# A change to a kernel

A Trainium2 kernel in raw Bass for eight cores. Each change is traced through the code before it is run; then its result is given, and at the end why.

## The inputs

The reference program's inputs, by name, type and shape, before any split over the cores:

~~~text
x: float32 [16, 256, 512]
ctx_2048: float32 [16, 256, 512]
mask_SxS2_bc0: bool [256, 256]
mask_BxS2_bk0: bool [16, 256]
L0_attn_Wqkv_w: float32 [576, 512]
L0_attn_Wqkv_b: float32 [576]
L0_attn_out_w: float32 [512, 512]
L0_attn_out_b: float32 [512]
L0_xattn_Wq: float32 [512, 512]
L0_xattn_bq: float32 [512]
L0_xattn_Wk: float32 [128, 512]
L0_xattn_bk: float32 [128]
L0_xattn_Wv: float32 [128, 512]
L0_xattn_bv: float32 [128]
L0_xattn_Wo: float32 [512, 512]
L0_xattn_bo: float32 [512]
L0_ffn_W0: float32 [2048, 512]
L0_ffn_bias0: float32 [2048]
L0_ffn_W1: float32 [512, 2048]
L0_ffn_bias1: float32 [512]
~~~

## The kernel

This version passes the check below. Parts that the changes do not touch are left out, as marked.

~~~python
from contextlib import ExitStack
import concourse.bass as bass
from concourse import mybir
ALU = mybir.AluOpType
ACT = mybir.ActivationFunctionType
AX = mybir.AxisListType
F32 = mybir.dt.float32
F32R = mybir.dt.float32r
BF16 = mybir.dt.bfloat16
F16 = mybir.dt.float16
U32 = mybir.dt.uint32
U8 = mybir.dt.uint8
I32 = mybir.dt.int32
CORES = 8
B = 16 // CORES
P = 128
D = 512
DC = D // P
S = 256
NT = S // P
# ... lines 21 to 23 left out
TT = TOK // P
BIG = 1e30
# ... lines 26 to 38 stand in the diff
        self.HD = head_dim
        self.NB = P // head_dim
        self.NH = self.NB * DC
# ... lines 42 to 47 stand in the diff
            width = P * (qt + 1) if causal else S
            n = 512 // width
# ... lines 50 to 52 left out
        for qt in range(NT):
            key_tiles = range(qt + 1) if causal else range(NT)
            for half in range(halves):
                blocks = [halves * j + half for j in range(4)]
                for kt in key_tiles:
                    first, last = (half, kt) == (0, 0), (half, kt) == (halves - 1, key_tiles[-1])
                    self.groups.append((qt, half, blocks, kt, first, last))
# ... lines 60 to 130 stand in the diff
shift_turn S0.0, max_unit S0.6-7, v_project S1, max_unit S0.8-9, q_project S1.0, max_unit S0.10, score_unit S0.0, max_unit S0.11,
score_unit S0.1-2, v_turn S1, shift_turn S0.1, score_unit S0.3, q_project S1.1, values_group S0.0, score_unit S0.4-7, max_unit S1.0,
# ... lines 133 to 158 left out
    for step in text.replace("\n", " ").split(","):
# ... lines 160 to 173 left out
def build(nc, a, out):
    SELF, CROSS = Attention("self", 32, True), Attention("cross", 16, False)
    with ExitStack() as es:
        def sb(stack, name, shape, dt):
            return stack.enter_context(nc.sbuf_tensor(name, shape, dt))
        def pb(stack, name, shape, dt=F32):
            return stack.enter_context(nc.psum_tensor(name, shape, dt))
        def sem(name):
            return es.enter_context(nc.semaphore(name))
        ident = sb(es, "ident", [P, P], F32)
# ... lines 184 to 194 stand in the diff
        with ExitStack() as early:
            probs = sb(early, "probs", [P, 2, 4, 512], F32)
# ... lines 197 to 200 left out
        recip = sb(es, "recip", [P, 512], F32)
        inverses = sb(es, "inverses", [P, 2, 16], F32)
        heads = sb(es, "heads", [P, 512], F32)
# ... lines 204 to 210 stand in the diff
        padc_words = sb(es, "padc_words", [P, B * NT // 4], U32)
        padc_f = sb(es, "padc_f", [P, B * NT], F32)
        bias0 = sb(es, "bias0", [P, FC], F32)
        for A in (SELF, CROSS):
# ... lines 215 to 226 left out
        CROSS.mask_q0 = sb(es, "cross_mask_q0", [P, NT, S], BF16)
        CROSS.mask_k0 = sb(es, "cross_mask_k0", [P, NT, S], BF16)
# ... lines 229 to 237 stand in the diff
            SELF.wkv = [sb(early, f"self_wkv{n}", [P, DC, P + SELF.VD], F32R) for n in range(2)]
# ... lines 239 to 246 left out
        operands = 8 * D + 8 * (P + SELF.VD) + 8 * (P + CROSS.VD) + 8 * DC * S + CROSS.NB * S
# ... lines 248 to 260 stand in the diff
            proj = [pb(early, f"proj{n}", [P, 512]) for n in range(2)]
# ... lines 262 to 264 left out
            sums_ps = pb(early, "sums_ps", [P, 512])
        even_ps, odd_ps = heads_ps, sums_ps
# ... lines 267 to 273 stand in the diff
            A.shift_rows = nc.dram_tensor(f"{A.name}_shift_rows", [B, NT, A.NH, P], F32, kind="Internal").ap()
            A.w = {k: a[f"{A.name}_{k}"] for k in ("wq", "wkv", "wo", "bq", "bk", "bv", "bo")}
        x_loaded = [[sem(f"x_loaded{m}{t}") for t in range(NT)] for m in range(B)]
        self_biases_in, cross_biases_in, masks_in, ffn_biases_in = (
            sem("self_biases_in"), sem("cross_biases_in"), sem("masks_in"), sem("ffn_biases_in"))
# ... lines 279 to 292 stand in the diff
            A.k_lo, A.kb_ready, A.v_ready, A.v_done, A.v_use_ready = (sem(f"{A.name}_{n}") for n in (
# ... lines 294 to 300 left out
            A.q_spilled, A.k_stacked = ([sem(f"{A.name}_{n}{m}") for m in range(B)] for n in ("q_spilled", "k_stacked"))
# ... lines 302 to 308 stand in the diff
        def score_bank(A, m, u):
# ... lines 310 to 324 left out
        SELF.wkv_chunk, SELF.wq_chunk, CROSS.wkv_chunk, SELF.wo_chunk, CROSS.wq_chunk, CROSS.wo_chunk = 0, 2, 3, 6, 9, 11
# ... lines 326 to 358 left out
        def _(sp):
# ... lines 360 to 387 left out
            def spill_q(A, m):
                sp.wait_ge(A.q_lo, DC * (m + 1))
                for part in range(2):
                    for t in range(NT):
                        sp.dma_start(A.q_rows[m, part, t], q_parts[m][part][:, :, t * P:(t + 1) * P].bitcast(F32)).then_inc(A.q_spilled[m], 16)
# ... lines 393 to 401 stand in the diff
            def spill_k(A, m):
                sp.wait_ge(A.k_lo, m + 1)
                for part in range(2):
                    sp.dma_start(A.k_rows[m, part], A.k_parts[part][:, :].bitcast(F32)).then_inc(k_spilled[m], 16)
# ... lines 406 to 412 stand in the diff
                    sp.dma_start(A.k_stack[m][row * A.HD:(row + 1) * A.HD, :, :].bitcast(F32), of).then_inc(A.k_stacked[m], 16)
# ... lines 414 to 448 stand in the diff
                sp.wait_ge(out_ready[t % 2], t // 2 + 1)
                sp.dma_start(out[t // NT, t % NT * P:(t % NT + 1) * P, :], x_keep[:, t // NT, t % NT, :]).then_inc(stored, 16)
            sp.wait_ge(stored, 16 * TT)
        @block.gpsimd
        def _(pool):
# ... lines 454 to 469 left out
            pool.affine_select(out=SELF.mask_q0[:, :, :], in_=SELF.mask_q0[:, :, :], compare_op=ALU.is_ge, fill=-BIG, base=0,
# ... lines 471 to 482 stand in the diff
                pool.tensor_tensor(low, staged(n), high.bitcast(F32), ALU.subtract).then_inc(split_lo_pool, 1)
            def bias_residual(A, m, t):
                if m == 0 and t == 0:
# ... lines 486 to 505 stand in the diff
                pool.wait_ge(padf_set, m + 1)
                pool.tensor_tensor(mask_q[m][:, :, :], CROSS.mask_q0[:, :, :], spread(pad_f[:, :], NT), ALU.add).then_inc(mask_q_ready, 1)
            def k_spread(A, m):
                pool.wait_ge(A.k_hi, m + 1)
                if m:
                    pool.wait_ge(A.max_ready, A.NU * m)
                else:
# ... lines 513 to 519 stand in the diff
                pool.wait_ge(e_ready, t + 1)
                pool.tensor_tensor(x_keep[:, t // NT, t % NT, :], x_keep[:, t // NT, t % NT, :], e16[:, t, :], ALU.add).then_inc(out_ready[0], 1)
        @block.scalar
        def _(act):
# ... lines 524 to 571 left out
            def exponential(A, m, u):
                place = probs_group[0] % 2
# ... lines 574 to 580 stand in the diff
                act.activation(probs[:, place, u % 4, :], score_bank(A, m, u)[1][:, :], ACT.Exp, bias=pad, scale=A.scale).then_inc(A.exp_done, 1)
# ... lines 582 to 606 stand in the diff
                    act.wait_ge(A.o_ready, NT * m + t)
# ... lines 608 to 610 left out
            def ffn_turned(t):
# ... lines 612 to 614 left out
            def gelu(n):
                f, t0, t1 = FFN_STEPS[n]
                cols = slice(t0 * P, t1 * P)
# ... lines 618 to 621 left out
                if n >= 2:
# ... lines 623 to 629 stand in the diff
        def _(dve):
            def split_low(n):
                high, low = chunks[n][1]
                dve.wait_ge(split_hi, n + 1)
                dve.tensor_tensor(low, staged(n), high.bitcast(F32), ALU.subtract).then_inc(split_lo_dve, 1)
# ... lines 635 to 691 stand in the diff
                                  xt[m][0][:, :, t * P:(t + 1) * P].bitcast(F32), ALU.subtract).then_inc(A.xt_lo, 1)
            def q_low(A, m, half):
# ... lines 694 to 736 left out
            def shifts(A, m, t):
                dve.wait_ge(A.max_done, A.NU * m + A.max_units_of_tile[t])
                if m:
# ... lines 740 to 774 stand in the diff
                                  ht[0][:, :, :].rearrange("p c q -> p (c q)").bitcast(F32), ALU.subtract).then_inc(A.ht_lo, 1)
            def add_residual(A, m, t):
# ... lines 777 to 779 left out
            def hidden(n):
                f, t0, t1 = FFN_STEPS[n]
                cols = slice(t0 * P, t1 * P)
                if n == 0:
                    dve.wait_ge(CROSS.pv_done, CROSS.NG * B)
                dve.wait_ge(gelu_done, n + 1)
# ... lines 786 to 794 stand in the diff
            dve.wait_ge(ffn_biases_in, 32)
# ... lines 796 to 802 left out
        def _(pe):
# ... lines 804 to 888 left out
            def score_unit(A, m, u):
                qt, half, blocks, kt, first, last = A.groups[u // 4]
# ... lines 891 to 901 stand in the diff
                    pe.wait_ge(A.shift_stacked[m][qt], 16)
# ... lines 903 to 909 stand in the diff
                mm.then_inc(A.score_ready, 1)
                freed[name] = (A.exp_done, A.NU * m + u + 1)
            groups = [0]
            def values_group(A, m, k):
                qt, half, blocks, kt, first, last = A.groups[k]
                pe.wait_ge(A.exp_done, A.NU * m + 4 * (k + 1))
                if k == 0:
                    pe.wait_ge(A.v_use_ready, (1 if A.causal else 2) * (m + 1))
# ... lines 918 to 924 stand in the diff
                    products = ((even_ps, odd_ps)[half], lambda g: A.v_use[m][:, kt, g, :]),
                    first, last = kt == 0, kt == NT - 1
                for out_ps, w_of in products:
                    for j, g in enumerate(blocks):
                        mm = pe.matmul(out_ps[32 * j:32 * j + 32, :], w_of(g), probs[:, groups[0] % 2, j, :],
# ... lines 930 to 1014 left out
    cores = []
    for c in range(CORES):
        own = {n: v[B * c:B * (c + 1)] for n, v in split.items()}
# ... lines 1018 to 1025 left out
~~~

## The check

Each version is built for the chip and then run in the instruction-level simulator with its race detector on. The run must end, and the outputs must be finite and agree with the reference within bounds. A version can fail by a data race, a semaphore race, a deadlock, NaN or inf, wrong values, a read of memory that it has not written, or a refusal by the build. The simulator fills memory that was never written with NaN and refuses most reads of bytes that still belong to an earlier tile.

## Change 1, to the kernel above

~~~diff
--- before.py
+++ after.py
@@ -26,13 +26,12 @@
 SHIFT_MAX = 1e29
 FLOOR = 3e38
 EPS = 1e-5
-SHIFT_ROW = 96
-STACK = 97
 SPLIT_CHUNKS = FC // 4 * 3
 FFN_STEPS = [(f, NT * m, NT * (m + 1)) for m in range(B) for f in range(SPLIT_CHUNKS)] + [(f, 0, TT) for f in range(SPLIT_CHUNKS, FC)]
 NSTEPS = len(FFN_STEPS)
 WARM_UP = 28
 LAG = 2
+FFN_NORMS = [(0, 0, 1), (1, 0), (1, 1)]
 class Attention:
     def __init__(self, name, head_dim, causal):
         self.name = name
@@ -42,6 +41,7 @@
         self.causal = causal
         self.KB = 1 if causal else self.NB
         self.VD = head_dim * self.KB
+        self.shift_row, self.stack = 3 * head_dim, 3 * head_dim + 1
         self.scale = float(head_dim) ** -0.5
         self.max_units = []
         for qt in range(NT):
@@ -60,71 +60,52 @@
         self.NG = len(self.groups)
         self.NU = 4 * self.NG
         assert self.NU == len(self.max_units)
-        self.by_dma = lambda m, t: not causal and m == 0
-        self.copies = lambda m, t: sum(1 if self.by_dma(*divmod(k, NT)) else 2 for k in range(NT * m + t + 1))
         self.groups_of_tile = [sum(g[0] <= t for g in self.groups) for t in range(NT)]
         self.max_units_of_tile = [sum(u[0] <= t for u in self.max_units) for t in range(NT)]
 def spread(ap, times):
     return ap.unsqueeze(1).broadcast_to([ap.shape[0], times, ap.shape[1]])
-def inverse_root(dve, var, n, tiles, sem, base):
-    r, a, h = tiles
-    dve.tensor_scalar(h, var, EPS, None, ALU.add).then_inc(sem, 1)
-    dve.wait_ge(sem, base + 1)
-    dve.tensor_scalar(a.bitcast(I32), h.bitcast(I32), 1, None, ALU.arith_shift_right).then_inc(sem, 1)
-    dve.wait_ge(sem, base + 2)
-    dve.tensor_scalar(r.bitcast(I32), a.bitcast(I32), -1, 0x5F3759DF, ALU.mult, ALU.add)
-    dve.tensor_scalar(h, h, -0.5, None, ALU.mult).then_inc(sem, 1)
-    for k in range(3):
-        start = base + 3 + (n + 1) * k
-        dve.wait_ge(sem, start)
-        for t in range(n):
-            dve.scalar_tensor_tensor(out=a[:, t:t + 1], in0=r[:, t:t + 1], scalar=h[:, t:t + 1], in1=r[:, t:t + 1], op0=ALU.mult, op1=ALU.mult).then_inc(sem, 1)
-        dve.wait_ge(sem, start + n)
-        dve.scalar_tensor_tensor(out=r, in0=a, scalar=1.5, in1=r, op0=ALU.add, op1=ALU.mult).then_inc(sem, 1)
 SYNC_ORDER = """
 load_x 0, load_chunk 0-1, load_x 1, load_chunk 2-3, load_biases C, load_biases S, load_chunk 4, spill_q S0, load_chunk 5, stack_k S0,
 spill_shift S0.0, stack_q S0.0, stack_shift S0.0, load_chunk 6, stack_q S0.1, stack_k S1, load_chunk 7, spill_shift S0.1, stack_shift S0.1,
-load_chunk 8, load_pad 0, spill_q S1, load_chunk 9, load_pad 1, stack_q S1.0, spill_shift S1.0, spill_k C0, stack_shift S1.0, load_chunk 10,
-stack_q S1.1, stack_k C0, spill_shift S1.1, load_chunk 11, stack_shift S1.1, spill_q C0, spill_shift C0.0, stack_q C0.0, stack_shift C0.0,
-spill_shift C0.1, stack_q C0.1, gather_sums C0.0, stack_shift C0.1, spill_k C1, spill_inverses C0.0, stack_k C1, load_chunk 12,
-spread_inverses C0.0, load_ffn_biases, spill_q C1, load_chunk 13, spill_shift C1.0, stack_q C1.0, stack_shift C1.0, gather_sums C0.1,
-spill_inverses C0.1, stack_q C1.1, spread_inverses C0.1, spill_shift C1.1, stack_shift C1.1, load_chunk 14-27
+load_chunk 8, load_pad 0, spill_q S1, load_chunk 9, load_pad 1, stack_q S1.0, spill_shift S1.0, spill_k C0, stack_shift S1.0,
+load_chunk 10, stack_q S1.1, stack_k C0, spill_shift S1.1, load_chunk 11, stack_shift S1.1, spill_q C0, spill_shift C0.0, stack_q C0.0,
+stack_shift C0.0, spill_shift C0.1, stack_q C0.1, stack_shift C0.1, spill_k C1, stack_k C1, load_chunk 12, load_ffn_biases, spill_q C1,
+load_chunk 13, spill_shift C1.0, stack_q C1.0, stack_shift C1.0, stack_q C1.1, spill_shift C1.1, stack_shift C1.1, load_chunk 14-27
 """
 POOL_ORDER = """
-split_low 3, bias_residual S0.0, split_low 4-5, bias_residual S0.1, split_low 6-8, bias_residual S1.0, query_mask 0, split_low 9,
-k_spread C0, clear_stack 0, bias_residual S1.1, clear_stack 1, query_mask 1, k_spread C1, split_low 10, normalise C0.0, head_low C0.0,
-split_low 11, bias_residual C0.0, normalise C0.1, bias_residual C0.1, head_low C0.1, split_low 12-15, bias_residual C1.0, split_low 16,
-bias_residual C1.1, split_low 17-27
+root S0, set_ones 0-1, split_low 3, bias_residual S0.0, root S1, split_low 4-5, bias_residual S0.1, split_low 6-8, bias_residual S1.0,
+query_mask 0, split_low 9, root C0, k_spread C0, bias_residual S1.1, query_mask 1, root C1, k_spread C1, split_low 10, head_low C0.0,
+split_low 11, bias_residual C0.0, bias_residual C0.1, head_low C0.1, ffn_root 0.0.1, split_low 12-15, bias_residual C1.0, split_low 16,
+bias_residual C1.1, split_low 17-21, ffn_root 1.0, split_low 22, ffn_root 1.1, split_low 23-27
 """
 SCALAR_ORDER = """
 split_high 0-1, turned_high S0.0-1, split_high 2, k_high S0, v_bias S0, q_high S0.0-1, split_high 3-4, turned_high S1.0-1, shift_copy S0.0,
-k_high S1, split_high 5, v_bias S1, q_high S1.0, exponential S0.0-2, shift_copy S0.1, exponential S0.3, split_high 6-7, exponential S0.4-10,
-head_high S0.0, exponential S0.11, q_high S1.1, split_high 8, head_high S0.1, k_high C0, split_high 9, shift_copy S1.0, v_bias C0,
-exponential S1.0-2, turned_high C0.0, exponential S1.3, turned_high C0.1, shift_copy S1.1, q_high C0.0, exponential S1.4-7, q_high C0.1,
-exponential S1.8, head_high S1.0, exponential S1.9-11, shift_copy C0.0, head_high S1.1, exponential C0.0-1, k_high C1, exponential C0.2-9,
-v_bias C1, exponential C0.10-15, turned_high C1.0-1, split_high 10, shift_copy C0.1, split_high 11, take_heads C0.0, q_high C1.0-1,
-exponential C0.16-23, head_high C0.0, exponential C0.24-30, shift_copy C1.0, exponential C0.31, take_heads C0.1, exponential C1.0-9,
-head_high C0.1, exponential C1.10-11, shift_copy C1.1, split_high 12, exponential C1.12-13, split_high 13, exponential C1.14-19,
-split_high 14, odd_lanes C1.0, exponential C1.20-23, split_high 15, exponential C1.24-28, split_high 16, exponential C1.29-31,
-ffn_turned 0-1, head_high C1.0, split_high 17, odd_lanes C1.1, gelu 0, split_high 18, gelu 1-3, split_high 19, gelu 4, head_high C1.1,
-split_high 20, gelu 5, split_high 21, gelu 6-7, split_high 22, gelu 8-9, ffn_turned 2-3, gelu 10-11, split_high 23, gelu 12-14,
-split_high 24, gelu 15-17, split_high 25, gelu 18, split_high 26, gelu 19-25, split_high 27, gelu 26-27
+k_high S1, split_high 5, v_bias S1, q_high S1.0, exponential S0.0-2, shift_copy S0.1, exponential S0.3, split_high 6-7,
+exponential S0.4-10, head_high S0.0, exponential S0.11, q_high S1.1, split_high 8, head_high S0.1, k_high C0, split_high 9,
+shift_copy S1.0, v_bias C0, exponential S1.0-2, turned_high C0.0, exponential S1.3, turned_high C0.1, shift_copy S1.1, q_high C0.0,
+exponential S1.4-7, q_high C0.1, exponential S1.8, head_high S1.0, exponential S1.9-11, shift_copy C0.0, head_high S1.1,
+exponential C0.0-1, k_high C1, exponential C0.2-9, v_bias C1, exponential C0.10-15, turned_high C1.0-1, split_high 10, shift_copy C0.1,
+split_high 11, q_high C1.0-1, exponential C0.16-23, head_high C0.0, exponential C0.24-30, shift_copy C1.0, exponential C0.31,
+exponential C1.0-9, head_high C0.1, exponential C1.10-11, shift_copy C1.1, split_high 12, exponential C1.12-13, split_high 13,
+exponential C1.14-19, split_high 14, exponential C1.20-23, split_high 15, exponential C1.24-28, split_high 16, exponential C1.29-31,
+ffn_turned 0-1, head_high C1.0, split_high 17, gelu 0, split_high 18, gelu 1-3, split_high 19, gelu 4, head_high C1.1, split_high 20,
+gelu 5, split_high 21, gelu 6-7, split_high 22, gelu 8-9, ffn_turned 2-3, gelu 10-11, split_high 23, gelu 12-14, split_high 24, gelu 15-17,
+split_high 25, gelu 18, split_high 26, gelu 19-25, split_high 27, gelu 26-27
 """
 VECTOR_ORDER = """
 norm_stats S0, set_idents, norm_apply S0, split_low 0-1, turned_low S0.0-1, set_masks, split_low 2, k_low S0, k_spread S0, v_for_use S0,
 norm_stats S1, q_low S0.0, max_scan S0.0, q_low S0.1, max_scan S0.1, norm_apply S1, max_scan S0.2-3, turned_low S1.0-1, max_scan S0.4,
-shifts S0.0, max_scan S0.5-7, k_low S1, max_scan S0.8-9, k_spread S1, max_scan S0.10-11, shifts S0.1, v_for_use S1, invert S0.0.0-1,
-normalise S0.0, max_scan S1.0-1, q_low S1.0-1, max_scan S1.2, head_low S0.0, invert S0.1.0-1, add_residual S0.0, normalise S0.1,
-max_scan S1.3, head_low S0.1, max_scan S1.4-5, shifts S1.0, k_low C0, add_residual S0.1, norm_stats C0, max_scan S1.6-9, norm_apply C0,
-max_scan S1.10, v_for_use C0, turned_low C0.0, max_scan S1.11, turned_low C0.1, shifts S1.1, invert S1.0.0-1, normalise S1.0, q_low C0.0,
-max_scan C0.0-11, q_low C0.1, max_scan C0.12-13, head_low S1.0, max_scan C0.14-15, shifts C0.0, invert S1.1.0, max_scan C0.16, invert S1.1.1,
-max_scan C0.17, normalise S1.1, max_scan C0.18-19, add_residual S1.0, head_low S1.1, max_scan C0.20, k_low C1, max_scan C0.21,
-add_residual S1.1, max_scan C0.22-26, norm_stats C1, max_scan C0.27-29, norm_apply C1, v_for_use C1, max_scan C0.30-31, shifts C0.1,
-turned_low C1.0-1, even_lanes C0.0, q_low C1.0, invert_rows C0.0, max_scan C1.0-9, q_low C1.1, max_scan C1.10-16, shifts C1.0,
-max_scan C1.17-19, even_lanes C0.1, max_scan C1.20, add_residual C0.0, invert_rows C0.1, max_scan C1.21-31, shifts C1.1, add_residual C0.1,
-ffn_norm 0.0.1, even_lanes C1.0, invert C1.0.0-1, normalise C1.0, head_low C1.0, even_lanes C1.1, hidden 0, invert C1.1.0, hidden 1,
-invert C1.1.1, hidden 2-3, normalise C1.1, add_residual C1.0, hidden 4, head_low C1.1, ffn_norm 1.0, add_residual C1.1, hidden 5-7,
-ffn_norm 1.1, hidden 8-27
+shifts S0.0, max_scan S0.5-7, k_low S1, max_scan S0.8-9, k_spread S1, max_scan S0.10-11, shifts S0.1, v_for_use S1, invert S0.0,
+normalise S0.0, max_scan S1.0-1, q_low S1.0-1, max_scan S1.2, head_low S0.0, invert S0.1, add_residual S0.0, normalise S0.1, max_scan S1.3,
+head_low S0.1, max_scan S1.4-5, shifts S1.0, k_low C0, add_residual S0.1, norm_stats C0, max_scan S1.6-9, norm_apply C0, max_scan S1.10,
+v_for_use C0, turned_low C0.0, max_scan S1.11, turned_low C0.1, shifts S1.1, invert S1.0, normalise S1.0, q_low C0.0, max_scan C0.0-11,
+q_low C0.1, max_scan C0.12-13, head_low S1.0, max_scan C0.14-15, shifts C0.0, invert S1.1, max_scan C0.16, max_scan C0.17, normalise S1.1,
+max_scan C0.18-19, add_residual S1.0, head_low S1.1, max_scan C0.20, k_low C1, max_scan C0.21, add_residual S1.1, max_scan C0.22-26,
+norm_stats C1, max_scan C0.27-29, norm_apply C1, v_for_use C1, max_scan C0.30-31, shifts C0.1, turned_low C1.0-1, invert C0.0,
+normalise C0.0, q_low C1.0, max_scan C1.0-9, q_low C1.1, max_scan C1.10-16, shifts C1.0, max_scan C1.17-19, invert C0.1, normalise C0.1,
+max_scan C1.20, add_residual C0.0, max_scan C1.21-31, shifts C1.1, add_residual C0.1, ffn_stats 0.0.1, ffn_norm 0.0.1, invert C1.0,
+normalise C1.0, head_low C1.0, invert C1.1, normalise C1.1, hidden 0, hidden 1, hidden 2-3, add_residual C1.0, hidden 4, head_low C1.1,
+ffn_stats 1.0, ffn_norm 1.0, add_residual C1.1, hidden 5-7, ffn_stats 1.1, ffn_norm 1.1, hidden 8-27
 """
 TENSOR_ORDER = """
 turn S0.0-1, k_project S0, v_project S0, v_turn S0, q_project S0.0-1, max_unit S0.0-3, turn S1.0-1, max_unit S0.4-5, k_project S1,
@@ -184,11 +165,11 @@
         ident16 = sb(es, "ident16", [P, P], BF16)
         ident_h = sb(es, "ident_h", [P, P], F16)
         x_keep = sb(es, "x_keep", [P, B, NT, D], F32)
-        stats = sb(es, "stats", [P, NT, 6], F32)
-        mv = sb(es, "mv", [P, NT, 2], F32)
-        square = sb(es, "square", [P, NT], F32)
-        half_var = sb(es, "half_var", [P, NT], F32)
-        rstd = sb(es, "rstd", [P, NT], F32)
+        stats = sb(es, "stats", [P, B, NT, 6], F32)
+        mv = sb(es, "mv", [P, B, NT, 2], F32)
+        var_eps = sb(es, "var_eps", [P, B, NT], F32)
+        rstd = sb(es, "rstd", [P, B, NT], F32)
+        minus_half = sb(es, "minus_half", [P, NT], F32)
         gate = sb(es, "gate", [P, 6], F32)
         stage = sb(es, "stage", [P, 2, 1024], F32)
         RING = 4
@@ -204,7 +185,6 @@
         ht = [sb(es, f"ht{n}", [P, DC, P], F32R) for n in range(2)]
         wo = [sb(es, f"wo{n}", [P, DC, D], F32R) for n in range(2)]
         ones_v = sb(es, "ones_v", [P, 2, 32], F32)
-        lane_half = sb(es, "lane_half", [P, 2], F32)
         mask_words = sb(es, "mask_words", [P, 2, NT, S // 4], U32)
         pad_words = sb(es, "pad_words", [P, S // 4], U32)
         pad_f = sb(es, "pad_f", [P, S], F32)
@@ -229,9 +209,9 @@
         with ExitStack() as early:
             SELF.mask_q0 = sb(early, "self_mask_q0", [P, NT, S], BF16)
             SELF.mask_k0 = sb(early, "self_mask_k0", [P, NT, S], BF16)
-            SELF.k_stack = [sb(early, f"self_k_stack{m}", [STACK, SELF.KB, S], F32R) for m in range(B)]
-        sums = sb(es, "sums", [P, 2, 512], F32)
-        k_stack1 = sb(es, "cross_k_stack1", [STACK, CROSS.KB, S], F32R)
+            SELF.k_stack = [sb(early, f"self_k_stack{m}", [SELF.stack, SELF.KB, S], F32R) for m in range(B)]
+        turned = sb(es, "turned", [P, 2 * 512 + 16], F32)
+        k_stack1 = sb(es, "cross_k_stack1", [P // 2, CROSS.KB, S], F32R)
         bias1 = SELF.bo
         with ExitStack() as early:
             wq = [sb(early, f"wq{n}", [P, DC, D], F32R) for n in range(2)]
@@ -248,13 +228,13 @@
         sb(es, "rest_of_operands", [P, operands - 4 * 4096], F32)
         with ExitStack() as early:
             x_norm = sb(early, "x_norm", [P, NT, D], F32)
-            CROSS.k_stack = [sb(early, "cross_k_stack0", [STACK, CROSS.KB, S], F32R), k_stack1]
+            CROSS.k_stack = [sb(early, "cross_k_stack0", [P // 2, CROSS.KB, S], F32R), k_stack1]
         xn16 = sb(es, "xn16", [P, TT, D], F16)
         xf = sb(es, "xf", [P, DC, TOK], F32R)
         with ExitStack() as early:
-            SELF.q_stack = [sb(early, f"self_q_stack{m}", [STACK, NT, SELF.NH, P], F32R) for m in range(B)]
+            SELF.q_stack = [sb(early, f"self_q_stack{m}", [SELF.stack, NT, SELF.NH, P], F32R) for m in range(B)]
         with ExitStack() as early:
-            CROSS.q_stack = [sb(early, "cross_q_stack", [STACK, NT, CROSS.NH, P], F32R)] * B
+            CROSS.q_stack = [sb(early, "cross_q_stack", [CROSS.stack, NT, CROSS.NH, P], F32R)] * B
         w0r.append([sb(es, f"w0r2{n}", [P, DC, 512], F32R) for n in range(2)])
         w1r.append([sb(es, f"w1r2{n}", [P, 4, D], F32R) for n in range(2)])
         with ExitStack() as early:
@@ -267,7 +247,6 @@
         turn_ps = [pb(es, f"ffn_turn{n}", [P, 2 * D], F16) for n in range(2)]
         up_ps = [pb(es, f"up{n}", [P, TOK]) for n in range(2)]
         down_ps = [pb(es, f"down{n}", [P, D]) for n in range(TT)]
-        inverse_rows = nc.dram_tensor("inverse_rows", [B, NT, 4, 2, 512], F32, kind="Internal").ap()
         for A in (SELF, CROSS):
             A.q_rows = nc.dram_tensor(f"{A.name}_q_rows", [B, 2, NT, P, DC, P], F32, kind="Internal").ap()
             A.k_rows = nc.dram_tensor(f"{A.name}_k_rows", [B, 2, P, S], F32, kind="Internal").ap()
@@ -279,14 +258,14 @@
         first_in, chunk_in = [sem(f"first_in{n}") for n in range(3)], [sem(f"chunk_in{n}") for n in range(2)]
         split_hi, split_lo_dve, split_lo_pool = sem("split_hi"), sem("split_lo_dve"), sem("split_lo_pool")
         ident_set, masks_set, consts_set, stacks_set = sem("ident_set"), sem("masks_set"), sem("consts_set"), sem("stacks_set")
-        ones_set = sem("ones_set")
+        halves_set = sem("halves_set")
         pad_loaded, padf_set, mask_q_ready = [sem(f"pad_loaded{m}") for m in range(B)], sem("padf_set"), sem("mask_q_ready")
-        odd_copied, mixed, swapped = sem("odd_copied"), sem("mixed"), sem("swapped")
-        sums_copied, inverted = sem("sums_copied"), sem("inverted")
-        sums_in, inverses_out, inverses_in = ([sem(f"{n}{k}") for k in range(NT)] for n in ("sums_in", "inverses_out", "inverses_in"))
+        divided = sem("divided")
         for A in (SELF, CROSS):
             A.ln_step, A.xn_ready, A.t_ready, A.xt_hi, A.xt_lo = (sem(f"{A.name}_{n}") for n in (
                 "ln_step", "xn_ready", "t_ready", "xt_hi", "xt_lo"))
+            A.eps_added, A.rooted = sem(f"{A.name}_eps_added"), sem(f"{A.name}_rooted")
+            A.turned_back, A.sums_turned = sem(f"{A.name}_turned_back"), sem(f"{A.name}_sums_turned")
             A.q_ready, A.q_hi, A.q_lo, A.k_ready, A.k_hi = (sem(f"{A.name}_{n}") for n in (
                 "q_ready", "q_hi", "q_lo", "k_ready", "k_hi"))
             A.v_turned = sem(f"{A.name}_v_turned")
@@ -302,7 +281,7 @@
             A.q_stacked, A.shift_spilled, A.shift_stacked = (
                 [[sem(f"{A.name}_{n}{m}{t}") for t in range(NT)] for m in range(B)] for n in ("q_stacked", "shift_spilled", "shift_stacked"))
         k_spilled = [sem(f"k_spilled{m}") for m in range(B)]
-        ffn_ln, ffn_xn_ready, ffn_t_ready, ffn_xt_ready = sem("ffn_ln"), sem("ffn_xn_ready"), sem("ffn_t_ready"), sem("ffn_xt_ready")
+        ffn_ln, ffn_eps_added, ffn_rooted, ffn_xn_ready, ffn_t_ready, ffn_xt_ready = sem("ffn_ln"), sem("ffn_eps_added"), sem("ffn_rooted"), sem("ffn_xn_ready"), sem("ffn_t_ready"), sem("ffn_xt_ready")
         up_ready, gelu_done, hid_ready, used = sem("up_ready"), sem("gelu_done"), sem("hid_ready"), sem("used")
         e_ready, out_ready, stored = sem("e_ready"), [sem("out_ready0"), sem("out_ready1")], sem("stored")
         block = es.enter_context(nc.Block())
@@ -393,9 +372,10 @@
             def stack_q(A, m, t):
                 sp.wait_ge(A.q_spilled[m], 16 * 2 * NT)
                 if not A.causal:
-                    sp.wait_ge(stacks_set, 3 + t)
                     if m:
                         sp.wait_ge(A.score_ready, A.NU * (m - 1) + 4 * A.groups_of_tile[t])
+                    else:
+                        sp.wait_ge(SELF.score_ready, SELF.NU * (t + 1))
                 for part, row in ((0, 0), (1, 1), (0, 2)):
                     sp.dma_start(A.q_stack[m][row * A.HD:(row + 1) * A.HD, t, :, :].rearrange("d (g c) q -> d g (c q)", c=DC).bitcast(F32),
                                  A.q_rows[m, part, t].rearrange("(g d) c q -> d g (c q)", d=A.HD)).then_inc(A.q_stacked[m][t], 16)
@@ -406,7 +386,7 @@
             def stack_k(A, m):
                 sp.wait_ge(A.k_lo, m + 1)
                 if not A.causal:
-                    sp.wait_ge(stacks_set, 2)
+                    sp.wait_ge(stacks_set, m + 1)
                     sp.wait_ge(k_spilled[m], 16 * 2)
                 for part, row in ((0, 0), (0, 1), (1, 2)):
                     of = A.k_parts[part][0:A.HD, :].unsqueeze(1).bitcast(F32) if A.causal else A.k_rows[m, part].rearrange("(g d) s -> d g s", d=A.HD)
@@ -414,35 +394,15 @@
             def spill_shift(A, m, t):
                 sp.wait_ge(A.shift_t_done, NT * m + t + 1)
                 sp.dma_start(A.shift_rows[m, t], A.shift_t[:, t, :].bitcast(F32)).then_inc(A.shift_spilled[m][t], 16)
-            def gather_sums(A, m, t):
-                k = NT * m + t
-                sp.wait_ge(sums_copied, 2 * (k + 1))
-                if k:
-                    sp.wait_ge(inverses_out[k - 1], 32)
-                for h in range(2):
-                    sp.dma_start(inverses[:, h, :], sums[A.HD * (1 - h):P:32, h, :]).then_inc(sums_in[k], 16)
-            def spill_inverses(A, m, t):
-                k = NT * m + t
-                sp.wait_ge(inverted, k + 1)
-                for h in range(2):
-                    sp.dma_start(inverse_rows[m, t, :, h].rearrange("j (p n) -> j p n", n=16), inverses[:, h, :]).then_inc(inverses_out[k], 16)
-            def spread_inverses(A, m, t):
-                k = NT * m + t
-                sp.wait_ge(inverses_out[k], 32)
-                if k:
-                    sp.wait_ge(A.heads_ready, k)
-                else:
-                    sp.wait_ge(SELF.heads_ready, NT * B)
-                sp.dma_start(recip[:, :], inverse_rows[m, t].rearrange("j h n -> (j h) n").unsqueeze(1).broadcast_to([A.NB, A.HD, 512])).then_inc(inverses_in[k], 16)
             def stack_shift(A, m, t):
                 sp.wait_ge(A.shift_spilled[m][t], 16)
                 if not A.causal:
-                    sp.wait_ge(stacks_set, 3 + t)
                     if m:
                         sp.wait_ge(A.score_ready, A.NU * (m - 1) + 4 * A.groups_of_tile[t])
-                sp.dma_start(A.q_stack[m][SHIFT_ROW:STACK, t, :, :].bitcast(F32), A.shift_rows[m, t:t + 1]).then_inc(A.shift_stacked[m][t], 16)
-            do = dict(load_x=load_x, load_chunk=load_chunk, load_biases=load_biases, load_ffn_biases=load_ffn_biases, load_pad=load_pad, spill_q=spill_q, stack_q=stack_q, spill_k=spill_k, stack_k=stack_k, spill_shift=spill_shift, stack_shift=stack_shift,
-                      gather_sums=gather_sums, spill_inverses=spill_inverses, spread_inverses=spread_inverses)
+                    else:
+                        sp.wait_ge(SELF.score_ready, SELF.NU * (t + 1))
+                sp.dma_start(A.q_stack[m][A.shift_row:A.stack, t, :, :].bitcast(F32), A.shift_rows[m, t:t + 1]).then_inc(A.shift_stacked[m][t], 16)
+            do = dict(load_x=load_x, load_chunk=load_chunk, load_biases=load_biases, load_ffn_biases=load_ffn_biases, load_pad=load_pad, spill_q=spill_q, stack_q=stack_q, spill_k=spill_k, stack_k=stack_k, spill_shift=spill_shift, stack_shift=stack_shift)
             for step, args in steps(SYNC_ORDER, SELF, CROSS):
                 do[step](*args)
             for t in range(TT):
@@ -471,12 +431,22 @@
                                pattern=[[P, NT], [-1, S]], channel_multiplier=1).then_inc(masks_set, 1)
             pool.affine_select(out=SELF.mask_k0[:, :, :], in_=SELF.mask_k0[:, :, :], compare_op=ALU.is_ge, fill=-BIG, base=0,
                                pattern=[[-P, NT], [1, S]], channel_multiplier=-1).then_inc(masks_set, 1)
-            for m in range(B):
-                pool.memset(CROSS.k_stack[m][0:SHIFT_ROW, :, :].bitcast(F32), 0.0).then_inc(stacks_set, 1)
-            pool.wait_ge(stacks_set, 2)
-            for m in range(B):
-                pool.memset(CROSS.k_stack[m][SHIFT_ROW:STACK, :, :].bitcast(F32), 1.0).then_inc(ones_set, 1)
-            pool.wait_ge(ones_set, B)
+            pool.memset(minus_half[:, :], -0.5).then_inc(halves_set, 1)
+            def set_ones(m):
+                pool.memset(CROSS.k_stack[m][:, :, :].bitcast(F32), 1.0).then_inc(stacks_set, 1)
+            def root(A, m):
+                pool.wait_ge(halves_set, 1)
+                pool.wait_ge(A.ln_step, 2 * NT * (m + 1))
+                roots(m, range(NT), A.eps_added, A.rooted, m + 1)
+            def ffn_root(m, *tiles):
+                k = FFN_NORMS.index((m, *tiles))
+                pool.wait_ge(ffn_ln, 2 * sum(len(n) - 1 for n in FFN_NORMS[:k + 1]))
+                roots(m, tiles, ffn_eps_added, ffn_rooted, k + 1)
+            def roots(m, tiles, eps_added, rooted, count):
+                cols = slice(tiles[0], tiles[-1] + 1)
+                pool.tensor_scalar(var_eps[:, m, cols], mv[:, m, cols, 1], EPS, None, ALU.add).then_inc(eps_added, 1)
+                pool.wait_ge(eps_added, count)
+                pool.tensor_tensor(rstd[:, m, cols], var_eps[:, m, cols], minus_half[:, cols], ALU.pow).then_inc(rooted, 1)
             def split_low(n):
                 high, low = chunks[n][1]
                 pool.wait_ge(split_hi, n + 1)
@@ -486,20 +456,13 @@
                     pool.wait_ge(self_biases_in if A.causal else cross_biases_in, 64)
                 pool.wait_ge(A.xn_ready, NT * m + t + 1)
                 pool.tensor_tensor(x_keep[:, m, t, :], x_keep[:, m, t, :], A.bo[:, :], ALU.add).then_inc(A.res_biased, 1)
-            def normalise(A, m, t):
-                pool.wait_ge(inverses_in[NT * m + t], 16)
-                pool.wait_ge(mixed, NT * m + t + 1)
-                pool.tensor_tensor(heads[:, :], heads[:, :], recip[:, :], ALU.mult).then_inc(A.heads_ready, 1)
             def head_low(A, m, t):
                 pool.wait_ge(A.ht_hi, NT * m + t + 1)
                 pool.tensor_tensor(ht[1][:, :, :].rearrange("p c q -> p (c q)"), heads[:, :],
                                    ht[0][:, :, :].rearrange("p c q -> p (c q)").bitcast(F32), ALU.subtract).then_inc(A.ht_lo, 1)
-            def clear_stack(t):
-                pool.wait_ge(SELF.score_ready, SELF.NU * (t + 1))
-                pool.memset(CROSS.q_stack[0][:, t, :, :].bitcast(F32), 0.0).then_inc(stacks_set, 1)
             def query_mask(m):
                 pool.wait_ge(pad_loaded[m], 16)
-                pool.wait_ge(consts_set, 13)
+                pool.wait_ge(consts_set, 12)
                 if m:
                     pool.wait_ge(mask_q_ready, m)
                 pool.tensor_scalar(pad_f[:, :], pad_words[:, :].bitcast(U8), -BIG, None, ALU.mult).then_inc(padf_set, 1)
@@ -513,7 +476,7 @@
                     pool.wait_ge(SELF.max_ready, SELF.NU * B)
                 for g in range(A.NB):
                     pool.tensor_scalar(A.k_blocks[m][:, g, :], A.k_parts[0][:, :].bitcast(F32), A.block_mask[:, g:g + 1], None, ALU.mult).then_inc(A.kb_ready, 1)
-            do = dict(split_low=split_low, query_mask=query_mask, k_spread=k_spread, bias_residual=bias_residual, clear_stack=clear_stack, normalise=normalise, head_low=head_low)
+            do = dict(split_low=split_low, set_ones=set_ones, root=root, ffn_root=ffn_root, query_mask=query_mask, k_spread=k_spread, bias_residual=bias_residual, head_low=head_low)
             for step, args in steps(POOL_ORDER, SELF, CROSS):
                 do[step](*args)
             for t in range(0, TT, 2):
@@ -574,7 +537,7 @@
                 if u % 4 == 0 and place in probs_read:
                     act.wait_ge(*probs_read[place])
                 if u == 0 and not A.causal and m == 0:
-                    act.wait_ge(consts_set, 13)
+                    act.wait_ge(consts_set, 12)
                 act.wait_ge(A.score_ready, A.NU * m + u + 1)
                 kt = A.groups[u // 4][3]
                 pad = 0.0 if A.causal else padc_f[:, m * NT + kt:m * NT + kt + 1]
@@ -582,25 +545,6 @@
                 if u % 4 == 3:
                     probs_read[place] = (A.pv_done, A.NG * m + u // 4 + 1)
                     probs_group[0] += 1
-            def take_heads(A, m, t):
-                k = NT * m + t
-                act.wait_ge(A.pv_done, A.NG * m + A.groups_of_tile[t])
-                if k:
-                    act.wait_ge(sums_in[k - 1], 32)
-                    act.wait_ge(A.ht_lo, k)
-                else:
-                    act.wait_ge(SELF.ht_lo, NT * B)
-                act.activation(sums[:, 0, :], even_ps[:, :], ACT.Copy).then_inc(sums_copied, 1)
-                act.activation(sums[:, 1, :], odd_ps[:, :], ACT.Copy).then_inc(sums_copied, 1)
-                act.activation(heads[:, :], odd_ps[:, :], ACT.Copy, scale=lane_half[:, 1:2]).then_inc(odd_copied, 1)
-            def odd_lanes(A, m, t):
-                act.wait_ge(A.pv_done, A.NG * m + A.groups_of_tile[t])
-                if NT * m + t:
-                    act.wait_ge(A.ht_lo, NT * m + t)
-                else:
-                    act.wait_ge(SELF.ht_lo, NT * B)
-                for h, to in ((1, heads[:, :]), (0, recip[:, :])):
-                    act.activation(to, odd_ps[:, :], ACT.Copy, scale=lane_half[:, h:h + 1]).then_inc(odd_copied, 1)
             def head_high(A, m, t):
                 act.wait_ge(A.heads_ready, NT * m + t + 1)
                 if NT * m + t:
@@ -623,7 +567,7 @@
                     act.wait_ge(hid_ready, n - 1)
                 act.activation(h16[:, n % 2, cols], up_ps[n % 2][:, cols], ACT.Gelu, bias=bias0[:, f:f + 1]).then_inc(gelu_done, 1)
             do = dict(split_high=split_high, turned_high=turned_high, q_high=q_high, k_high=k_high, v_bias=v_bias, shift_copy=shift_copy, exponential=exponential,
-                      take_heads=take_heads, odd_lanes=odd_lanes, head_high=head_high, ffn_turned=ffn_turned, gelu=gelu)
+                      head_high=head_high, ffn_turned=ffn_turned, gelu=gelu)
             for step, args in steps(SCALAR_ORDER, SELF, CROSS):
                 do[step](*args)
         @block.vector
@@ -635,57 +579,49 @@
             for m in range(B):
                 dve.memset(SELF.v_use[m][:, :, :, :], 0.0).then_inc(consts_set, 1)
                 dve.memset(CROSS.v_use[m][:, :, :, :], 1.0).then_inc(consts_set, 1)
-                dve.memset(SELF.k_stack[m][SHIFT_ROW:STACK, :, :].bitcast(F32), 1.0).then_inc(consts_set, 1)
+                dve.memset(SELF.k_stack[m][SELF.shift_row:SELF.stack, :, :].bitcast(F32), 1.0).then_inc(consts_set, 1)
             dve.memset(ones_v[:, :, :], 1.0).then_inc(consts_set, 1)
             def set_idents():
                 dve.wait_ge(ident_set, 8)
                 dve.tensor_copy(ident16[:, :], ident[:, :]).then_inc(consts_set, 1)
                 dve.tensor_copy(ident_h[:, :], ident[:, :]).then_inc(consts_set, 1)
             def set_masks():
-                dve.wait_ge(ident_set, 8)
-                dve.tensor_reduce(lane_half[:, :], CROSS.block_mask[:, :].rearrange("p (j h) -> p h j", h=2), AX.X, ALU.add).then_inc(consts_set, 1)
                 dve.wait_ge(masks_in, 48)
                 dve.tensor_scalar(CROSS.mask_q0[:, :, :], mask_words[:, 0].bitcast(U8), -BIG, None, ALU.mult).then_inc(consts_set, 1)
                 dve.tensor_scalar(CROSS.mask_k0[:, :, :], mask_words[:, 1].bitcast(U8), -BIG, None, ALU.mult).then_inc(consts_set, 1)
                 dve.tensor_scalar(padc_f[:, :], padc_words[:, :].bitcast(U8), -BIG, None, ALU.mult).then_inc(consts_set, 1)
-                dve.wait_ge(consts_set, 13)
-            statistics_read = [None]
-            def statistics(rows, tiles, arrived, step, base):
+                dve.wait_ge(consts_set, 12)
+            def statistics(m, tiles, arrived, step, base):
                 for t, rows_in in zip(tiles, arrived):
                     dve.wait_ge(*rows_in)
-                    dve.bn_stats(stats[:, t, :], rows[:, t, :]).then_inc(step, 1)
-                n, cols = len(tiles), slice(tiles[0], tiles[-1] + 1)
-                dve.wait_ge(step, base + n)
-                if statistics_read[0]:
-                    dve.wait_ge(*statistics_read[0])
+                    dve.bn_stats(stats[:, m, t, :], x_keep[:, m, t, :]).then_inc(step, 1)
+                dve.wait_ge(step, base + len(tiles))
                 dve.memset(gate[:, 4:5], 0.0)
                 for t in tiles:
-                    dve.bn_aggr(mv[:, t, :], stats[:, t, :]).then_inc(step, 1)
-                dve.wait_ge(step, base + 2 * n)
-                inverse_root(dve, mv[:, cols, 1], n, (rstd[:, cols], square[:, cols], half_var[:, cols]), step, base + 2 * n)
+                    dve.bn_aggr(mv[:, m, t, :], stats[:, m, t, :]).then_inc(step, 1)
             def norm_stats(A, m):
+                if not A.causal:
+                    dve.wait_ge(SELF.xn_ready, NT * (m + 1))
                 arrived = [(x_loaded[m][t], 16) if A.causal else (SELF.o_done, NT * m + t + 1) for t in range(NT)]
-                statistics(x_keep[:, m], range(NT), arrived, A.ln_step, (5 * NT + 6) * m)
+                statistics(m, range(NT), arrived, A.ln_step, 2 * NT * m)
             def norm_apply(A, m):
-                dve.wait_ge(A.ln_step, (5 * NT + 6) * (m + 1))
+                dve.wait_ge(A.rooted, m + 1)
                 if m:
                     dve.wait_ge(A.t_ready, NT * m)
                 elif not A.causal:
                     dve.wait_ge(SELF.t_ready, NT * B)
                 for t in range(NT):
-                    dve.tensor_scalar(x_norm[:, t, :], x_keep[:, m, t, :], mv[:, t, 0:1], rstd[:, t:t + 1], ALU.subtract, ALU.mult).then_inc(A.xn_ready, 1)
-                statistics_read[0] = (A.xn_ready, NT * (m + 1))
-            ffn_signals = [0]
+                    dve.tensor_scalar(x_norm[:, t, :], x_keep[:, m, t, :], mv[:, m, t, 0:1], rstd[:, m, t:t + 1], ALU.subtract, ALU.mult).then_inc(A.xn_ready, 1)
+            def ffn_stats(m, *tiles):
+                k = FFN_NORMS.index((m, *tiles))
+                dve.wait_ge(CROSS.xn_ready, NT * (m + 1))
+                arrived = [(CROSS.o_done, NT * m + t + 1) for t in tiles]
+                statistics(m, tiles, arrived, ffn_ln, 2 * sum(len(n) - 1 for n in FFN_NORMS[:k]))
             def ffn_norm(m, *tiles):
-                last = NT * m + tiles[-1] + 1
-                arrived = [(CROSS.o_done, NT * m + t + 1) for t in tiles]
-                statistics(x_keep[:, m], tiles, arrived, ffn_ln, ffn_signals[0])
-                ffn_signals[0] += 5 * len(tiles) + 6
-                dve.wait_ge(ffn_ln, ffn_signals[0])
+                dve.wait_ge(ffn_rooted, FFN_NORMS.index((m, *tiles)) + 1)
                 dve.wait_ge(CROSS.t_ready, NT * B)
                 for t in tiles:
-                    dve.tensor_scalar(xn16[:, NT * m + t, :], x_keep[:, m, t, :], mv[:, t, 0:1], rstd[:, t:t + 1], ALU.subtract, ALU.mult).then_inc(ffn_xn_ready, 1)
-                statistics_read[0] = (ffn_xn_ready, last)
+                    dve.tensor_scalar(xn16[:, NT * m + t, :], x_keep[:, m, t, :], mv[:, m, t, 0:1], rstd[:, m, t:t + 1], ALU.subtract, ALU.mult).then_inc(ffn_xn_ready, 1)
             def turned_low(A, m, t):
                 dve.wait_ge(A.xt_hi, NT * m + t + 1)
                 dve.tensor_tensor(xt[m][1][:, :, t * P:(t + 1) * P], proj[t][:, :].rearrange("p (c q) -> p c q", c=DC),
@@ -740,35 +676,46 @@
                     dve.wait_ge(A.shift_t_ready, NT * (m - 1) + t + 1)
                 dve.tensor_scalar(A.shift[:, t, :].rearrange("p (g c) -> p g c", c=DC), A.row_max[:, t, :, :], -1.0, SHIFT_MAX,
                                   ALU.mult, ALU.min).then_inc(A.shift_ready, 1)
-            def even_lanes(A, m, t):
-                wanted = ((0, heads[:, :]),) if A.by_dma(m, t) else ((0, heads[:, :]), (1, recip[:, :]))
-                dve.wait_ge(odd_copied, A.copies(m, t))
-                for h, to in wanted:
-                    dve.scalar_tensor_tensor(out=to, in0=even_ps[:, :], scalar=lane_half[:, h:h + 1], in1=to, op0=ALU.mult, op1=ALU.add).then_inc(mixed, 1)
-            def invert_rows(A, m, t):
-                dve.wait_ge(sums_in[NT * m + t], 32)
-                dve.reciprocal(inverses[:, :, :], inverses[:, :, :]).then_inc(inverted, 1)
-            def invert(A, m, t, part):
+            def invert(A, m, t):
+                k = NT * m + t
+                dve.wait_ge(A.pv_done, A.NG * m + A.groups_of_tile[t])
                 if A.causal:
-                    dve.wait_ge(A.pv_done, A.NG * m + A.groups_of_tile[t])
-                    if NT * m + t:
-                        dve.wait_ge(A.heads_ready, NT * m + t)
+                    if k:
+                        dve.wait_ge(A.heads_ready, k)
+                    dve.transpose(recip[:, :], sums_ps[:, :]).then_inc(A.sums_turned, 1)
+                    dve.wait_ge(A.sums_turned, k + 1)
+                    dve.reciprocal(inverses[:, 0, :], recip[:, :].rearrange("p (n b) -> p n b", b=32)[:, :, 0]).then_inc(A.recip_done, 1)
+                    dve.wait_ge(A.recip_done, k + 1)
+                    dve.transpose(recip[:, :].rearrange("p (n b) -> p n b", b=32), inverses[:, 0, :].unsqueeze(2).broadcast_to([P, 16, 32])).then_inc(A.turned_back, 1)
                 else:
-                    dve.wait_ge(mixed, A.copies(m, t))
-                of = sums_ps if A.causal else recip
-                cols = slice(part * 256, (part + 1) * 256)
-                dve.reciprocal(recip[:, cols], of[:, cols]).then_inc(A.recip_done, 1)
+                    if k:
+                        dve.wait_ge(divided, 2 * k)
+                    else:
+                        dve.wait_ge(SELF.ht_lo, NT * B)
+                    dve.transpose(turned[:, 0:512], even_ps[:, :]).then_inc(A.sums_turned, 1)
+                    dve.transpose(turned[:, 528:1040], odd_ps[:, :]).then_inc(A.sums_turned, 1)
+                    dve.wait_ge(A.sums_turned, 2 * (k + 1))
+                    dve.reciprocal(inverses[:, :, :], turned[:, 16:1040].rearrange("p (h n b) -> p h n b", h=2, b=32)[:, :, :, 0]).then_inc(A.recip_done, 1)
             def normalise(A, m, t):
-                dve.wait_ge(A.recip_done, 2 * (NT * m + t + 1) if A.causal else 2 * (t + 1))
+                k = NT * m + t
                 if A.causal:
-                    if NT * m + t:
-                        dve.wait_ge(A.ht_lo, NT * m + t)
+                    dve.wait_ge(A.turned_back, k + 1)
+                    if k:
+                        dve.wait_ge(A.ht_lo, k)
                     dve.tensor_tensor(heads[:, :], heads_ps[:, :], recip[:, :], ALU.mult).then_inc(A.heads_ready, 1)
                 else:
-                    dve.memset(gate[:, 5:6], 0.0)
-                    dve.stream_shuffle(recip[:, :], recip[:, :], [(lane + A.HD) % 32 for lane in range(32)]).then_inc(swapped, 1)
-                    dve.wait_ge(swapped, t + 1)
-                    dve.tensor_tensor(heads[:, :], heads[:, :], recip[:, :], ALU.mult).then_inc(A.heads_ready, 1)
+                    dve.wait_ge(A.recip_done, k + 1)
+                    if k:
+                        dve.wait_ge(A.heads_ready, k)
+                    lanes = recip[:, :].rearrange("p (n b) -> p n b", b=32)
+                    for h, first in ((0, 0), (1, 528)):
+                        values = turned[:, first:first + 512].rearrange("p (n b) -> p n b", b=32)
+                        own = slice(A.HD * h, A.HD * (h + 1))
+                        dve.tensor_tensor(lanes[:, :, own], values[:, :, own], inverses[:, h, :].unsqueeze(2).broadcast_to([P, 16, A.HD]), ALU.mult).then_inc(divided, 1)
+                    dve.wait_ge(divided, 2 * (k + 1))
+                    if k:
+                        dve.wait_ge(A.ht_lo, k)
+                    dve.transpose(heads[:, :], recip[:, :]).then_inc(A.heads_ready, 1)
             def head_low(A, m, t):
                 dve.wait_ge(A.ht_hi, NT * m + t + 1)
                 dve.tensor_tensor(ht[1][:, :, :].rearrange("p c q -> p (c q)"), heads[:, :],
@@ -786,9 +733,9 @@
                 if n >= RING:
                     dve.wait_ge(used, n - RING + 1)
                 dve.tensor_copy(hid[:, n % RING, cols], h16[:, n % 2, cols]).then_inc(hid_ready, 1)
-            do = dict(split_low=split_low, set_idents=set_idents, set_masks=set_masks, norm_stats=norm_stats, norm_apply=norm_apply, ffn_norm=ffn_norm, turned_low=turned_low,
+            do = dict(split_low=split_low, set_idents=set_idents, set_masks=set_masks, norm_stats=norm_stats, norm_apply=norm_apply, ffn_stats=ffn_stats, ffn_norm=ffn_norm, turned_low=turned_low,
                       q_low=q_low, k_low=k_low, k_spread=k_spread, v_for_use=v_for_use, max_scan=max_scan,
-                      shifts=shifts, even_lanes=even_lanes, invert_rows=invert_rows, invert=invert, normalise=normalise, head_low=head_low,
+                      shifts=shifts, invert=invert, normalise=normalise, head_low=head_low,
                       add_residual=add_residual, hidden=hidden)
             for step, args in steps(VECTOR_ORDER, SELF, CROSS):
                 do[step](*args)
@@ -891,11 +838,8 @@
                 g = blocks[u % 4]
                 masked = not A.causal or kt == qt
                 if u == 0:
-                    if A.causal and m == 0:
-                        pe.wait_ge(stacks_set, 2)
-                    elif m == 0:
-                        pe.wait_ge(consts_set, 13)
-                        pe.wait_ge(ones_set, B)
+                    if m == 0 and not A.causal:
+                        pe.wait_ge(consts_set, 12)
                     pe.wait_ge(A.k_stacked[m], 16 * 3)
                 if u == (4 * A.groups_of_tile[qt - 1] if qt else 0):
                     pe.wait_ge(A.q_stacked[m][qt], 16 * 3)
@@ -903,7 +847,7 @@
                 name, score = score_bank(A, m, u)
                 wait_free(name)
                 out = score[:, :]
-                mm = pe.matmul(out, A.k_stack[m][:, 0 if A.causal else g, kt * P:(kt + 1) * P],
+                mm = pe.matmul(out, A.k_stack[m][0:A.stack, 0 if A.causal else g, kt * P:(kt + 1) * P],
                                A.q_stack[m][:, qt, g * DC:(g + 1) * DC, :], start=True, stop=not masked)
                 if masked:
                     mm = pe.matmul(out, ident16[:, :], spread(A.mask_k0[:, kt, qt * P:(qt + 1) * P], DC), start=False, stop=True)
@@ -918,7 +862,7 @@
                 if first:
                     wait_free("heads")
                 if last:
-                    freed["heads"] = (A.heads_ready, NT * m + qt + 1) if A.causal else (mixed, A.copies(m, qt))
+                    freed["heads"] = (A.heads_ready, NT * m + qt + 1) if A.causal else (A.sums_turned, 2 * (NT * m + qt + 1))
                 if A.causal:
                     products = (heads_ps, lambda g: A.v_use[m][:, kt, 0, :]), (sums_ps, lambda g: ones_v[:, half, :])
                 else:
~~~

### Trace

1. Hunks in order.
- Constants: `SHIFT_ROW`/`STACK` become `A.shift_row`/`A.stack`; `FFN_NORMS` is added; `by_dma`, `copies` and `inverse_root` go.
- Step orders: all but TENSOR_ORDER are edited.
- SBUF: `stats`, `mv` and `rstd` gain a batch axis; `var_eps`, `minus_half` and `turned` are new; `lane_half` and `sums` go; the cross stacks shrink.
- Semaphores: `eps_added`, `rooted`, `turned_back`, `sums_turned`, `divided` and `halves_set` are new; `mixed`, `swapped`, `odd_copied`, `ones_set` and others go.
- SP: `stack_q`, `stack_k` and `stack_shift` wait differently; the sums round trip goes.
- Pool: `set_ones`, `root` and `ffn_root` are new; `clear_stack` and `normalise` go.
- Scalar: `take_heads` and `odd_lanes` go.
- Vector: statistics, `invert` and `normalise` are rewritten.
- PE: score operand rows, waits and `freed["heads"]`.

2. Row arithmetic. SELF has `3 * 32` = 96, stack 97, as before. CROSS has shift row 48, stack 49. Cross `stack_k` fills rows 0-47 by three DMAs of 16 rows; `stack_q` does the same, and `stack_shift` fills 48:49. The matmul takes `k_stack[m][0:A.stack, ...]`, 49 rows against 49 rows of `q_stack`. No gap row remains, so the removed zero fill has nothing to cover. Row 48 of K is 1.0 from `set_ones`, which fills all 64 partitions.

3. Is row 48 ordered for PE? `sp.wait_ge(stacks_set, m + 1)` precedes the DMAs, and PE waits `A.k_stacked[m]` for 48. For m=0 the wait is 1, for m=1 it is 2. Memset, DMA and matmul form a chain, and the fill cannot overwrite the DMA's rows.

4. SELF's `k_stack` row 96 is memset by Vector. PE lost its `stacks_set` wait. `set_masks` ends with `wait_ge(consts_set, 12)`, then `k_low S0` raises `k_lo`, then `stack_k` runs. The count is 3*2+1+2+3 = 12. The old 13 included `lane_half`. Closed by that chain.

5. Aliasing of the cross `q_stack`. Each SELF stack is 2*16*128*4 = 16384 bytes; the cross one is 32768, so tile t lies on SELF stack t. `clear_stack` carried `SELF.score_ready, SELF.NU * (t + 1)`; `stack_q` and `stack_shift` now carry it for m=0. For m=1 the score count of the previous batch remains. The old bytes are released.

6. `turned` is 1040*4 = 4160 bytes; the early region under it is 1024+1024+2*1024 = 4096. `k_stack1` therefore starts past that region, and its early memset touches no SELF mask or stack. The first `turned` write follows CROSS `pv_done`, which PE raises after all SELF scores and max units. Growth elsewhere is tens of bytes, and the total cannot be formed.

7. Statistics counts. Each call adds NT + NT = 4. S0 reaches 4, S1 starts at base 4 and reaches 8; `root` waits 4 and 8. For the FFN, bases are 0, 4, 6 and the waits 4, 6, 8, while each call adds 4, 2, 2. `ffn_rooted` counts 1, 2, 3. Equal.

8. Does a second norm overwrite `stats`, `mv` or `rstd` still read? `norm_stats C` waits `SELF.xn_ready, NT*(m+1)`, and `ffn_stats` waits `CROSS.xn_ready`. These increments belong to the instructions that read `mv` and `rstd`, and they follow Pool's `rooted`, so Pool's reads are covered too. Pool's eps add is separated from `pow` by `wait_ge(eps_added, count)`, as the Trainium skill (GPSIMD Engine Reference) asks of Pool results that another core might read. `minus_half` is behind `halves_set`. All operands are SBUF, same shape [P, n]. The Trainium skill does not say whether Pool takes `pow`.

9. Can `root` close a cycle? `root S1` needs `norm_stats S1`; Vector before it needs chunks 0-2, which it splits itself. `root C0` needs `add_residual S0.1`; both S0 bias steps and split_low 6-9 stand before it on Pool. SP reaches `load_chunk 9` after `spill_q S1`, whose `q_low S1` is earlier on Vector. `root C1` needs max scans of C0 up to 26; `k_spread C0` and `query_mask 0` are earlier. No cycle.

10. `ffn_root 0.0.1` now stands ahead of split_low 12. It needs `ffn_stats 0.0.1`, behind `shifts C1.1` and `add_residual C0.1`. Scalar can reach exponential C1.19 before `split_high 14` needs the stage freed by split_low 12. `shift_copy C1.1` and `head_high C0.1` are earlier still. PE's exact placement of the C0.1 output product is left out; the visible orders close.

11. Cross inversion indices. The block transpose gives `turned[32j+c, 32n+r] = even[32j+r, 32n+c]`. Even sums sit in rows 16-31, thus at column 16+32n; odd sums in rows 0-15, at 528+32n. The view `turned[:, 16:1040]` with h stride 512 and index 0 gives 16+32n and 528+32n; n=15 gives 496 and 1008. Value slices are 0:16 of the even part and 16:32 of the odd part, filling all 32 lanes of `recip`. The gap 512:528 is never read. The second transpose restores the layout into `heads`.

12. Cross reuse. k=0 waits `SELF.ht_lo, 4`, which lies after the last SELF reads of `recip`, `inverses` and `heads`. k=1 waits `divided, 2`, k=3 waits 6, before `turned` is overwritten. `normalise` waits `heads_ready, k` before rewriting `recip`, and `ht_lo, k` before `heads`. PE's bank release is `sums_turned, 2*(k+1)`, raised by both PSUM reads. The Trainium skill (PSUM) demands separation of PE and Vector per bank × quadrant; this wait gives it.

13. SELF inversion. All 32 sum rows of a block are equal since `ones_v` is ones. Column 0 of each block holds column 32n+c at partition 32j+c; the broadcast transpose gives each row that inverse. Waits `sums_turned`, `recip_done`, `turned_back` at k+1 order each stage; `heads_ready, k` guards `recip` and `inverses`. PE is released by `heads_ready`.

14. Moved steps. `normalise C0.1` needs `ht_lo` 1 from Pool's `head_low C0.0`, ahead of `ffn_root`. `normalise C1.0` needs 2, also ahead. `normalise C1.1` needs 3, from `head_low C1.0` just before it on Vector. Every wait has an earlier source.

15. Weighing: no fault stands in the printed lines. The riskiest new access is the transpose overwriting `turned` while divisions may still read it, closed by `dve.wait_ge(divided, 2 * k)`. Residual doubt lies in Pool's `pow`, the broadcast operand of `transpose`, and the omitted PE order. The forecast is a pass.

Verdict before the run: it passes the check (chance of passing: 77 in 100).

### Result

The version passed the check. It also gave the right result on a Trainium2 chip.

## Why change 1 passed

A near version failed with a data race:

~~~text
RaceCondition: Serialization hazard (Pool instruction with Q7 core 2 writing SBUF partitions 32-47 then Pool instruction with Q7 core 0 writing SBUF partitions 32-47): the earlier instruction is Pool instruction #20 and engine Pool is only synchronized with Pool instructions through #19 when the current instruction issues; two Q7 cores both reading, or both writing, the same 16 SBUF partitions at the same time can corrupt data and hang the Pool engine (seen on trn2 hardware). Make the Pool engine wait for the earlier instruction's completion before it issues the current one.
Earlier instruction:
[cut]
~~~

From that version to this one (the hunks that bear on the fault; one other is left out):

~~~diff
--- before.py
+++ after.py
@@ -212,5 +212,5 @@
             SELF.k_stack = [sb(early, f"self_k_stack{m}", [SELF.stack, SELF.KB, S], F32R) for m in range(B)]
         turned = sb(es, "turned", [P, 2 * 512 + 16], F32)
-        k_stack1 = sb(es, "cross_k_stack1", [CROSS.stack, CROSS.KB, S], F32R)
+        k_stack1 = sb(es, "cross_k_stack1", [P // 2, CROSS.KB, S], F32R)
         bias1 = SELF.bo
         with ExitStack() as early:
@@ -229,5 +229,5 @@
         with ExitStack() as early:
             x_norm = sb(early, "x_norm", [P, NT, D], F32)
-            CROSS.k_stack = [sb(early, "cross_k_stack0", [CROSS.stack, CROSS.KB, S], F32R), k_stack1]
+            CROSS.k_stack = [sb(early, "cross_k_stack0", [P // 2, CROSS.KB, S], F32R), k_stack1]
         xn16 = sb(es, "xn16", [P, TT, D], F16)
         xf = sb(es, "xf", [P, DC, TOK], F32R)
@@ -434,5 +434,5 @@
             pool.memset(minus_half[:, :], -0.5).then_inc(halves_set, 1)
             def set_ones(m):
-                pool.memset(CROSS.k_stack[m][32:CROSS.stack, :, :].bitcast(F32), 1.0).then_inc(stacks_set, 1)
+                pool.memset(CROSS.k_stack[m][:, :, :].bitcast(F32), 1.0).then_inc(stacks_set, 1)
             def root(A, m):
                 pool.wait_ge(halves_set, 1)
@@ -848,5 +848,5 @@
                 wait_free(name)
                 out = score[:, :]
-                mm = pe.matmul(out, A.k_stack[m][:, 0 if A.causal else g, kt * P:(kt + 1) * P],
+                mm = pe.matmul(out, A.k_stack[m][0:A.stack, 0 if A.causal else g, kt * P:(kt + 1) * P],
                                A.q_stack[m][:, qt, g * DC:(g + 1) * DC, :], start=True, stop=not masked)
                 if masked:
~~~

The place most easily broken is the Pool fill of the new cross `k_stack`. By the message, two Q7 cores writing the same 16 partitions at once can corrupt data and hang Pool. The settled fact that applies is that a Pool compute instruction counts its cores from its operand's start partition.

The near version filled `CROSS.k_stack[m][32:CROSS.stack, :, :]`, partitions 32 to 48. There core 0 owns 32-47, while in any Pool instruction starting at partition 0, core 2 owns them. The message names exactly this pair of cores.

The earlier instruction, #20, is likely the `ALU.pow` into `rstd` in `root S0`. `POOL_ORDER` puts `set_ones 0-1` right behind it, and `pool.wait_ge(eps_added, count)` covers only the eps add before it, which fits "through #19". The two write different buffers, so the hazard is the shared partitions, not the data.

Here `pool.memset(CROSS.k_stack[m][:, :, :].bitcast(F32), 1.0)` starts at 0, so core 2 keeps 32-47 in both instructions. The stack has `P // 2` = 64 partitions, and the matmul reads `[0:A.stack, ...]`, 49 rows. Rows 0-47 are overwritten by `stack_k` after `sp.wait_ge(stacks_set, m + 1)`. Whether 49 allocated rows filled from 0 would also pass was not run.

The trace in hindsight. The forecast was right, but the real risk was missed: step 2 noted that `set_ones` "fills all 64 partitions" without asking which core writes each, and step 15 named the `turned` overwrite instead. Steps 11 and 12 soundly close the transposes. Step 14 is false in "from `head_low C1.0` just before it on Vector": `invert C1.1` stands between that step and `normalise C1.1`. The needed count of 3 is right. Steps 6 and 10 lean on the PE order, most of which is left out. The result settles the open doubts: Pool's `pow` and the broadcast input of `transpose` are accepted, and gave right values on the chip too.

To carry over, when a Pool instruction is added or its operand re-sliced, count its Q7 cores from the operand's start partition and compare with the earlier Pool instructions that Pool is not yet synchronized with; where two operands share a group of 16 partitions, a different start without a completion wait or an explicit drain between them lets two cores both read, or both write, those partitions, even in unrelated buffers.
